# A change to a kernel

A Trainium2 kernel in raw Bass. Each change is traced through the code before it is run; then its result is given, and at the end why.

## The inputs

From the reference program:

~~~python
kernel_name = 'mk_early_fusion_embed_d1_tok_img512_r4_c27e4c'
~~~

The reference program's inputs, by name, type and shape:

~~~text
x: float32 [64, 3, 224, 224]
x_txt: int32 [64, 77]
L0_tok_W: float32 [128, 2352]
L0_tok_b: float32 [128]
L0_tok_class_token: float32 [1, 128]
L0_tok_pos_embed: float32 [65, 128]
L0_txt_p: float32 [1]
L0_attn_Wl: float32 [16, 128, 128]
L0_attn_bl: float32 [16, 128]
L0_attn_Wq: float32 [16, 128, 32]
L0_attn_Wk: float32 [16, 128, 32]
L0_attn_Wv: float32 [16, 128, 32]
L0_attn_Wo: float32 [128, 512]
L0_attn_bo: float32 [128]
L0_ffn_gate_w: float32 [16, 128]
L0_ffn_re_w1: float32 [16, 128, 512]
L0_ffn_re_b1: float32 [16, 512]
L0_ffn_re_w2: float32 [16, 512, 128]
L0_ffn_re_b2: float32 [16, 128]
L0_ffn_se_w1: float32 [2, 128, 512]
L0_ffn_se_b1: float32 [2, 512]
L0_ffn_se_w2: float32 [2, 512, 128]
L0_ffn_se_b2: float32 [2, 128]
~~~

## The kernel

This version passes the check below. Parts that the changes do not touch are left out, as marked.

~~~python
import concourse.bass as bass
from concourse import mybir
from contextlib import ExitStack
F32 = mybir.dt.float32
BF16 = mybir.dt.bfloat16
I32 = mybir.dt.int32
U32 = mybir.dt.uint32
ALU = mybir.AluOpType
ACT = mybir.ActivationFunctionType
AX = mybir.AxisListType
IMAGES, CHANNELS, SIDE = 64, 3, 224
GRID, PATCH = 8, 28
D = 128
PATCHES = GRID * GRID
# ... lines 15 to 21 stand in the diff
MAIN = 128
TAIL = SEQ - MAIN
EXPERTS, SHARED, HIDDEN, TOPK = 16, 2, 512, 4
ALL_EXPERTS = EXPERTS + SHARED
FB = HIDDEN // 128
TILES = TOKENS // 128
PASS = 2 * 128
PASSES = -(-TOKENS // PASS)
PADDED = PASSES * PASS
DISPATCHED = PADDED // 128
STEPS = 6
SLOT_TILES = -(-(TOKENS * TOPK // 128 + EXPERTS) // STEPS) * STEPS
# ... lines 34 to 37 left out
ROW = D + 1
MASKED = -1e30
LN_EPS = 1e-5
TREE_LEVELS = 6
def build(nc, x, x_txt, tok_W, tok_b, tok_cls, tok_pos, txt_p, Wl, bl, Wq, Wk, Wv, Wo, bo,
          gate_w, re_w1, re_b1, re_w2, re_b2, se_w1, se_b1, se_w2, se_b2, out):
    ctx = ExitStack()
    with ctx:
        def sb(name, shape, dt=F32):
            return ctx.enter_context(nc.sbuf_tensor(name, shape, dt))
        def sem(name):
            return ctx.enter_context(nc.semaphore(name))
        bank = [ctx.enter_context(nc.psum_tensor(f"bank{i}", [128, 512], F32)) for i in range(8)]
        hT = sb("hT", [D, PADDED])
# ... lines 52 to 58 stand in the diff
        centre = sb("centre", [128, 128])
        mean_of = sb("mean_of", [128, 128])
        eps_col = sb("eps_col", [128, 1])
        posT = sb("posT", [D, 1 + PATCHES])
        patch_b = sb("patch_b", [D, 1])
        poly = sb("poly", [D, 1])
        qkv_w = sb("qkv_w", [D, 3, HEADS, HD])
        qkv_b = sb("qkv_b", [128, 3 * QUADS])
        woT = sb("woT", [128, QUADS, D])
        out_b = sb("out_b", [D, 1])
        head_rows = sb("head_rows", [128, QH])
        gate_wT = sb("gate_wT", [D, EXPERTS])
        b1T = sb("b1T", [128, ALL_EXPERTS * FB])
        b2_rows = sb("b2_rows", [ALL_EXPERTS, D])
# ... lines 73 to 79 stand in the diff
        wqkv_sb = region[:, o:o + HEADS * 3 * HD].rearrange("p (h c d) -> p h c d", h=HEADS, c=3)
        o += HEADS * 3 * HD
        wo_sb = region[:, o:o + HEADS * HD]
        assert o + HEADS * HD <= W_ELEMS
        tokens_in, patchw_in, attnw_in, ffnb_in = (sem(n) for n in ("tokens_in", "patchw_in", "attnw_in", "ffnb_in"))
        pool_const = sem("pool_const")
        dve_const = sem("dve_const")
        zero_rows = sem("zero_rows")
        setup_mm = sem("setup_mm")
        setup_ev = sem("setup_ev")
        fold_mm = sem("fold_mm")
        fold_ev = sem("fold_ev")
        passed = sem("passed")
# ... lines 93 to 106 stand in the diff
        posc = sb("posc", [D, 2])
        def setup_loads(sp):
            sp.dma_start(tok_i[:, :], x_txt).then_inc(tokens_in, 16)
            sp.dma_start(p_row[:, :], txt_p.rearrange("(a n) -> a n", a=1)).then_inc(tokens_in, 16)
            sp.dma_start(w_raw, tok_W).then_inc(patchw_in, 16)
# ... lines 112 to 118 stand in the diff
            wo_sets = wo_sb.rearrange("p (c e a n) -> p c a e n", c=2, a=2, e=2)
            wo_quads = Wo.rearrange("p (c a e n) -> p c a e n", c=2, a=2, e=2)
# ... lines 121 to 123 left out
            sp.dma_start(bl_raw, bl).then_inc(attnw_in, 16)
            sp.dma_start(bo_col[:, :], bo.rearrange("(p a) -> p a", a=1)).then_inc(attnw_in, 16)
            sp.dma_start(gate_raw, gate_w).then_inc(ffnb_in, 16)
            sp.dma_start(b1_raw[0:EXPERTS * FB, :], re_b1.rearrange("e (f p) -> (e f) p", p=128)).then_inc(ffnb_in, 16)
            sp.dma_start(b1_raw[EXPERTS * FB:ALL_EXPERTS * FB, :],
                         se_b1.rearrange("e (f p) -> (e f) p", p=128)).then_inc(ffnb_in, 16)
# ... lines 130 to 135 stand in the diff
                                    base=0, pattern=[[-1, 128]], channel_multiplier=1).then_inc(pool_const, 1)
            nc.gpsimd.memset(mean_of[:, :], 1.0 / D).then_inc(pool_const, 1)
            nc.gpsimd.memset(eps_col[:, :], LN_EPS).then_inc(pool_const, 1)
            pool.wait_ge(pool_const, 4)
# ... lines 140 to 170 stand in the diff
                                            wqkv_sb[:, 4 * j + k, :, :], start=True, stop=True)
                last.then_inc(fold_mm, 1)
# ... lines 173 to 179 stand in the diff
                    if c == 2:
                        g, q = 2 * (g // 2) + q // 2, 2 * (g % 2) + q % 2
                    last = nc.tensor.matmul(bank[5][32 * q:32 * q + 32, c * QUADS + g:c * QUADS + g + 1],
                                            wqkv_sb[:, h, c, :], blT[:, h:h + 1], start=True, stop=True)
            last.then_inc(fold_mm, 1)
            pe.wait_ge(fold_ev, QUADS + 2)
            for k in range(QUADS):
# ... lines 187 to 193 stand in the diff
            nc.vector.tensor_copy(poly_row[:, 1:2], p_row[:, :]).then_inc(dve_const, 1)
            n, done = 2, 2
            while n < D:
                dve.wait_ge(dve_const, done)
                nc.vector.tensor_tensor(poly_row[:, n:n + 1], poly_row[:, n // 2:n // 2 + 1],
                                        poly_row[:, n // 2:n // 2 + 1], ALU.mult).then_inc(dve_pow, 1)
                dve.wait_ge(dve_pow, done - 1)
                nc.vector.tensor_scalar(poly_row[:, n + 1:2 * n], poly_row[:, 1:n], poly_row[:, n:n + 1], None,
                                        ALU.mult).then_inc(dve_const, 1)
                n, done = 2 * n, done + 1
            dve.wait_ge(patchw_in, 64)
            nc.vector.tensor_tensor(clsT_src, cls_raw, pos_raw[0:1, :], ALU.mult).then_inc(dve_const, 1)
            nc.vector.memset(head_rows[:, :], 0.0).then_inc(dve_const, 1)
# ... lines 207 to 226 stand in the diff
                dve.wait_ge(fold_mm, j + 1)
                nc.vector.tensor_copy(qkv_w[:, :, QH * j:QH * j + QH, :],
                                      bank[j][:, 0:QH * 96].rearrange("p (h c d) -> p c h d", h=QH, c=3)).then_inc(fold_ev, 1)
            dve.wait_ge(fold_mm, QUADS + 1)
            nc.vector.tensor_copy(woT[:, :, :], bank[4][:, :].rearrange("p (k d) -> p k d", k=QUADS)).then_inc(fold_ev, 1)
            dve.wait_ge(fold_mm, QUADS + 2)
# ... lines 233 to 239 stand in the diff
        def carve(n, parts=128):
            a = work[0:parts, wk[0]:wk[0] + n]
            wk[0] += n
# ... lines 243 to 247 left out
        step = carve(TEXT, IMAGES)
# ... lines 249 to 256 left out
        HALF = 4
        TURNS_1 = IMAGES // (2 * HALF)
# ... lines 259 to 261 left out
        tree_bc = xT[0:TEXT, 0:IMAGES * TEXT].bitcast(BF16).rearrange("p (k b t) -> p k b t", k=2, t=TEXT)
# ... lines 263 to 273 left out
        def tree_rows_dve(dve):
            n = [0]
            def link(ins):
                n[0] += 1
                ins.then_inc(tree_row, 1)
# ... lines 279 to 283 left out
            link(nc.vector.tensor_scalar(step, push, 2.0, -1.0, ALU.mult, ALU.add))
            link(nc.vector.memset(qlen[:, 0:1], 2.0))
            link(nc.vector.tensor_tensor_scan(qlen[:, 1:], step[:, 1:], ones_row[:, 1:], 2.0, ALU.add, ALU.max))
# ... lines 287 to 302 left out
            assert n[0] == TREE_ROW, n[0]
        TREE_ROW = 21
        def tree_sp(sp):
# ... lines 306 to 308 left out
            for k in range(2):
                src = tree_dram[k:k + 1, :, :].rearrange("k b t -> k (b t)").to_broadcast([TEXT, IMAGES * TEXT])
                sp.dma_start(xT[0:TEXT, 0:IMAGES * TEXT].bitcast(BF16)[:, k * IMAGES * TEXT:(k + 1) * IMAGES * TEXT],
                             src).then_inc(tree_in, 16)
# ... lines 313 to 318 stand in the diff
            last.then_inc(tree_colmm, 1)
            pe.wait_ge(tree_col, 2)
            with pe.Fori(0, TURNS_1) as i:
                patch_piece(pe, i, 0)
                for lv in range(TREE_LEVELS):
                    w = 2 << lv
                    lo, hi = (0, TEXT + w) if lv < TREE_LEVELS - 1 else (TEXT, TEXT + w)
                    for u in range(2):
                        if lv == 0:
                            pe.wait_ge(tree_start[u], 3 * (i + 1))
                            pe.wait_ge(tree_h[u], i + 1)
                        else:
                            pe.wait_ge(tree_ev[u], i * 11 + 2 * lv)
                            pe.wait_ge(tree_pw[u], i * 5 + lv)
                        for b in range(HALF):
                            last = nc.tensor.matmul(bank[2 * u][0:TEXT, b * (hi - lo):(b + 1) * (hi - lo)],
                                                    par_t[u][:, b, 0:TEXT], seq_t[u][:, b, lo:hi], start=True, stop=True)
                        if lv < TREE_LEVELS - 1:
                            for b in range(HALF):
# ... lines 338 to 345 stand in the diff
                        last = nc.tensor.matmul(bank[2 * u + 1][:, b * TEXT:(b + 1) * TEXT], seq_t[u][:, b, TEXT:TEXT + D],
                                                identb[0:TEXT, 0:TEXT], start=True, stop=True)
                    last.then_inc(tree_mm[u], 1)
        hT_img = hT[:, 0:TOKENS].rearrange("p (b s) -> p b s", s=SEQ)
        def tree_dve(dve):
# ... lines 351 to 354 left out
            dve.wait_ge(tree_col, 1)
            nc.vector.tensor_copy(lr_cols, tree_cols[:, 2:4, :].rearrange("p k b -> p b k")).then_inc(tree_col, 1)
# ... lines 357 to 365 stand in the diff
                for u in range(2):
                    b0 = i * (2 * HALF) + u * HALF
# ... lines 368 to 374 left out
                for lv in range(TREE_LEVELS):
                    w = 2 << lv
                    for u in range(2):
                        dve.wait_ge(tree_mm[u], i * 7 + lv + 1)
                        if lv < TREE_LEVELS - 1:
                            src = bank[2 * u][0:TEXT, 0:HALF * (TEXT + w)].rearrange("p (b c) -> p b c", b=HALF)
                            nc.vector.tensor_copy(seq_t[u][:, :, 0:TEXT], src[:, :, 0:TEXT]).then_inc(tree_ev[u], 1)
                            nc.vector.tensor_copy(seq_t[u][:, :, TEXT + w:TEXT + 2 * w],
                                                  src[:, :, TEXT:TEXT + w]).then_inc(tree_ev[u], 1)
# ... lines 384 to 392 stand in the diff
                if more:
                    spread_x(nc.vector, dve, i, PIECES + 2)
# ... lines 395 to 399 left out
                                            posc[:, 1:2], None, ALU.mult).then_inc(tree_h[u], 1)
            with dve.Fori(0, TURNS_1 - 1) as i:
# ... lines 402 to 421 stand in the diff
        CHUNKS = IMAGES // CHUNK_IMAGES
        assert CHUNKS // 2 == TURNS_1
        CP = CHUNK_IMAGES * PATCHES
# ... lines 425 to 475 stand in the diff
            dve.sem_inc(patch_ev[0], 1)
            dve.sem_inc(patch_ev[1], 1)
            nc.vector.tensor_copy(hT_img[:, :, 0:1].rearrange("p b s -> p (b s)"),
                                  posc[:, 0:1].to_broadcast([D, IMAGES])).then_inc(cls_done, 1)
        def patch_out(dve, i, u):
            dve.wait_ge(piece_mm, i * PIECES + (RING + (u + 1) * (PIECES // 2)))
            nc.vector.scalar_tensor_tensor(
                hT_img[:, bass.ds(i * (2 * CHUNK_IMAGES) + u * CHUNK_IMAGES, CHUNK_IMAGES), 1:1 + PATCHES],
                bank[4 + u][:, 0:CP].rearrange("p (b t) -> p b t", b=CHUNK_IMAGES), patch_b[:, :],
                posT[:, 1:1 + PATCHES].unsqueeze(1).to_broadcast([D, CHUNK_IMAGES, PATCHES]),
# ... lines 486 to 489 left out
        fill = region[:, 0:FT * ROW].rearrange("p (j c) -> p j c", c=ROW)
        fill_ready, fill_out = sem("fill_ready"), sem("fill_out")
        SPARE = 128 * FT
        def fill_pool(pool):
            pool.wait_ge(piece_mm, RING + PIECES * TURNS_1)
            nc.gpsimd.memset(fill, 0.0).then_inc(fill_ready, 1)
            pool.wait_ge(fill_ready, 1)
            nc.gpsimd.iota(fill.bitcast(I32)[:, :, D], pattern=[[1, FT]], base=ASSIGNED,
# ... lines 498 to 505 left out
        UNITS = -(-TOKENS // LW)
        LGROUPS = 4
        PER = UNITS // LGROUPS
        norm_sems = [sem(f"ln_{n}") for n in ("centred", "copied", "squared", "var", "sd", "rs", "spread", "done")]
        class Norm:
            def __init__(self, index):
                self.units, self.groups = index * UNITS, index * LGROUPS
                self.over = self.units + UNITS
                self.centred, self.copied, self.squared, self.var, self.sd, self.rs, self.spread, self.done = norm_sems
                self.sq = [work[:, u * LW:(u + 1) * LW] for u in range(3)]
                self.sdev = work[:, 3 * LW:3 * LW + TILES]
                self.rstd = work[:, 3 * LW + TILES:3 * LW + 2 * TILES]
            def cols(self, k):
                return slice(k * LW, min(k * LW + LW, TOKENS))
# ... lines 520 to 544 left out
            def pe_spread(self, pe, c):
                pe.wait_ge(self.rs, self.groups + c + 1)
                for k in self.group(c):
                    if k >= 2:
                        pe.wait_ge(self.done, self.units + k - 1)
# ... lines 550 to 559 left out
            def act(self, act):
                for c in range(LGROUPS):
                    for k in self.group(c):
                        act.wait_ge(self.centred, self.units + k + 1)
                        n = len(self.tiles(k)) * 128
                        nc.scalar.copy(xT[:, self.cols(k)], bank[k % 2][:, 0:n]).then_inc(self.copied, 1)
# ... lines 566 to 575 left out
            def dve(self, dve):
                for c in range(LGROUPS):
# ... lines 578 to 580 left out
                    for k in self.group(c):
                        dve.wait_ge(self.spread, self.units + k + 1)
                        x = xT[:, self.cols(k)]
                        nc.vector.tensor_tensor(x, x, bank[(3, 7)[k % 2]][:, 0:len(self.tiles(k)) * 128], ALU.mult).then_inc(self.done, 1)
        norm1 = Norm(0)
        norm2 = Norm(1)
        assert LGROUPS * PER == UNITS
        wk[0] = 0
# ... lines 589 to 592 left out
        v_main = [carve(HEADS * HD) for _ in range(2)]
        v_tail = carve(QUADS * HD)
        v_own = carve(HEADS * HD).rearrange("p (r j d) -> p r j d", r=SETS, j=OWN)
        nmax, rsum, rinv = (carve(HEADS) for _ in range(3))
# ... lines 597 to 601 left out
        q_tail = carve(HEADS * BLOCK).rearrange("p (g h s) -> p g h s", g=QUADS, h=QH)
        parity = carve(2)
        assert wk[0] <= 9600, wk[0]
        QZ_AT = W_ELEMS - HEADS * SEQ - 2 * QUADS * MAIN
        k_own = region[:, QZ_AT:QZ_AT + 2 * QUADS * MAIN].rearrange("p (g e s) -> p g e s", g=QUADS, e=2)
        probsT = region[:, W_ELEMS - HEADS * SEQ:].rearrange("p (r j s) -> p r j s", r=SETS, j=OWN)
# ... lines 608 to 611 left out
        pad_ready = sem("pad_ready")
# ... lines 613 to 621 left out
        def at(i, u, per, c):
# ... lines 623 to 632 stand in the diff
            pool.wait_ge(mask_ready, 2)
# ... lines 634 to 641 left out
        def qk_fill(pe, u, j):
            for k in range(3 * j, min(3 * j + 3, 8)):
                c, g = divmod(k, QUADS)
                last = nc.tensor.matmul(bank[6 + j % 2][:, (k - 3 * j) * SEQ:(k - 3 * j + 1) * SEQ],
                                        qkv_w[:, c, QH * g:QH * g + QH, :], xs[:, u, 0:SEQ], start=True, stop=True)
# ... lines 647 to 654 left out
        def st_fill(pe, u):
            for p in range(2):
                nc.tensor.matmul(bank[6 + p][:, 0:2 * SEQ], identb[:, :], mask_tail[:, :, :], start=True, stop=False)
                for k in range(2):
                    for a in range(2):
                        last = nc.tensor.matmul(bank[6 + p][64 * a:64 * a + 64, k * SEQ:(k + 1) * SEQ],
                                                q_tail[:, 2 * p + a, 2 * k:2 * k + 2, :],
                                                qk[u][:, QUADS + 2 * p + a, :], start=False, stop=(k == 1))
# ... lines 663 to 665 left out
        def s_fill(pe, u):
            for g in range(QUADS):
# ... lines 668 to 677 left out
        def attn_pe(pe):
            pe.wait_ge(mask_dma, MASK_DMA)
            pe.wait_ge(fold_ev, FOLD_EV)
# ... lines 681 to 688 left out
            pe.wait_ge(pad_ready, PADS)
# ... lines 690 to 705 left out
            with pe.Fori(0, IMAGES // 2) as i:
                for u in range(2):
                    w = 1 - u
                    def t_fill(r):
                        if r < SETS - 1:
                            pe.wait_ge(norm_done, at(i, u, HEADS - OWN, OWN * r + OWN))
# ... lines 712 to 739 left out
                    settle(pe)
                    f_tail_fill()
                    pe.wait_ge(qk_ev, at(i, u, 3, 6))
                    settle(pe)
# ... lines 744 to 749 left out
                    settle(pe)
# ... lines 751 to 761 left out
                    settle(pe)
# ... lines 763 to 771 left out
                                                start=(r == 0), stop=(r == SETS - 1))
# ... lines 773 to 779 stand in the diff
            def spread(u):
                nc.gpsimd.tensor_tensor(q_tail[:, :, :, 0:TAIL],
                                        qk[u][:, 0:QUADS, MAIN:SEQ].unsqueeze(2).to_broadcast([128, QUADS, QH, TAIL]),
                                        head_rows[:, :].unsqueeze(1).unsqueeze(3).to_broadcast([128, QUADS, QH, TAIL]), ALU.mult).then_inc(qt_ready, 1)
            def own_keys(u):
                for e in range(2):
                    nc.gpsimd.tensor_scalar(k_own[:, :, e, :], qk[u][:, QUADS:, 0:MAIN], parity[:, e:e + 1], 0.0,
# ... lines 787 to 795 left out
            def norm(r):
                for j in range(OWN):
# ... lines 798 to 803 stand in the diff
            nc.gpsimd.memset(xs[:, :, SEQ:], 0.0).then_inc(pad_ready, 1)
            nc.gpsimd.memset(q_tail[:, :, :, TAIL:], 0.0).then_inc(pad_ready, 1)
            nc.gpsimd.memset(probsT_t[:, :, 0:MAIN], 0.0).then_inc(pad_ready, 1)
            nc.gpsimd.memset(probs_t[:, :, SEQ:], 0.0).then_inc(pad_ready, 1)
            pool.wait_ge(dve_const, SETUP_ROWS)
            nc.gpsimd.tensor_tensor(parity, head_rows[:, 0:2], head_rows[:, 2:4], ALU.add).then_inc(pad_ready, 1)
            pool.wait_ge(pad_ready, PADS)
# ... lines 811 to 820 left out
            with pool.Fori(0, IMAGES // 2) as i:
                for u in range(2):
                    w = 1 - u
                    pool.wait_ge(rinv_done, at(i, u, 4, 1))
                    settle(pool)
                    norm(0)
                    pool.wait_ge(qk_ev, at(i, u, 3, 3 + 2))
                    settle(pool)
                    spread(w)
                    pool.wait_ge(rinv_done, at(i, u, 4, 2))
                    settle(pool)
                    norm(1)
                    pool.wait_ge(rinv_done, at(i, u, 4, 3))
                    settle(pool)
                    norm(2)
                    pool.wait_ge(qk_ev, at(i, u, 3, 3 + 3))
                    settle(pool)
                    own_keys(w)
                    pool.wait_ge(v_mm, at(i, u, 2, 2 + 2))
                    settle(pool)
                    stage(w, bass.ds(i * (2 * SEQ) + (u + 3) * SEQ, SEQ))
                    pool.wait_ge(v_ev, at(i, u, 2, 2 + 2))
                    settle(pool)
                    own_values()
                    pool.wait_ge(rinvt_done, at(i, u, 1, 2))
                    settle(pool)
                    norm_tail()
        def attn_act(act):
            def v_evac(u):
                nc.scalar.copy(v_main[u], bank[7][:, :]).then_inc(v_ev, 1)
            def v_tail_evac():
                nc.scalar.copy(v_tail, bank[6][:, 0:SETS * HD]).then_inc(v_ev, 1)
# ... lines 853 to 861 left out
            act.wait_ge(pad_ready, PADS)
# ... lines 863 to 889 left out
        def attn_dve(dve):
# ... lines 891 to 910 left out
            def image(i, u, first):
# ... lines 912 to 916 left out
                def inverse(r):
                    dve.wait_ge(exp_done, at(i, u, HEADS, OWN * r + OWN))
# ... lines 919 to 974 left out
        def weights_sp(sp):
            sp.wait_ge(piece_mm, RING + PIECES * TURNS_1)
            sp.wait_ge(fold_mm, QUADS + 3)
# ... lines 978 to 988 left out
        wk[0] = 9600 - KEEP
# ... lines 990 to 996 left out
        before = carve(64).bitcast(BF16)
        ones_b = carve(64).bitcast(BF16)
        assert wk[0] <= 9600, wk[0]
        wk[0] = 0
# ... lines 1001 to 1023 left out
        def norm2_gate_pe(pe):
            t = 0
            def logits_of(c):
                nonlocal t
                pe.wait_ge(norm2.done, norm2.units + (c + 1) * PER)
                while t < min(2 * (c + 1) * PER, TILES):
                    j, n = divmod(t, GB)
                    ins = nc.tensor.matmul(bank[4 + j][:, n * EXPERTS:(n + 1) * EXPERTS],
                                           xT[:, t * 128:(t + 1) * 128], gate_wT[:, :], start=True, stop=True)
                    t += 1
                    if t % GB == 0 or t == TILES:
                        ins.then_inc(gate_mm, 1)
# ... lines 1036 to 1072 left out
        def gate_dve(dve):
            n = [0]
            def link(ins):
                n[0] += 1
                ins.then_inc(gate_v, 1)
# ... lines 1078 to 1158 left out
        wk[0] = 0
# ... lines 1160 to 1169 left out
        def shared_act(act):
            act.wait_ge(gate_done, 1)
            with act.Fori(0, PASSES // 2) as i:
                for v in range(2):
                    act.wait_ge(sh_mm, i * (2 * HIDDENS) + (v + 1) * HIDDENS)
                    nc.scalar.copy(x_pass[v], xT[:, bass.ds(i * (2 * PASS) + v * PASS, PASS)]).then_inc(pass_in, 1)
                    for e in range(SHARED):
                        for k in range(FB):
                            act.wait_ge(sh_mm, i * (2 * HIDDENS) + (v * HIDDENS + e * FB + k + 1 + 2 * HIDDENS))
                            if k == 0:
                                act.wait_ge(sh_out, i * (2 * SHARED) + (v * SHARED + e + 1))
                            nc.scalar.activation(act_s[e][:, k, :], bank[k][:, 0:PASS], ACT.Gelu,
                                                 bias=b1T[:, (EXPERTS + e) * FB + k:(EXPERTS + e) * FB + k + 1]).then_inc(sh_act, 1)
        def shared_pe(pe):
            pe.wait_ge(early_w, EARLY_W)
            with pe.Fori(0, PASSES // 2) as i:
                for v in range(2):
                    pe.wait_ge(pass_in, i * 2 + v + 1)
                    for a in range(2):
                        pe.wait_ge(send_row[a], i * 6 + (3 * v + 3))
                        nc.tensor.transpose(bank[6 + a][:, 0:128], x_pass[v][:, a * 128:(a + 1) * 128], ident[:, :]).then_inc(turn_mm[a], 1)
                    for e in range(SHARED):
                        for k in range(FB):
                            pe.wait_ge(sh_act, i * (2 * HIDDENS) + (v * HIDDENS + e * FB + k + 1))
# ... lines 1194 to 1196 left out
                    for e in range(SHARED):
                        for k in range(FB):
                            pe.wait_ge(sh_act, i * (2 * HIDDENS) + (v * HIDDENS + e * FB + k + 1 + FB))
# ... lines 1200 to 1202 left out
        def shared_dve(dve):
            dve.sem_inc(sh_mm, 2 * HIDDENS)
            dve.sem_inc(sh_act, FB)
# ... lines 1206 to 1209 left out
            def turn(i, first):
                for v in range(2):
                    for a in range(2):
# ... lines 1213 to 1216 left out
                        nc.vector.tensor_copy(send[a][:, :, 0:D], bank[6 + a][:, 0:128].unsqueeze(1).to_broadcast([128, TOPK, D])).then_inc(send_row[a], 1)
                        nc.vector.tensor_copy(send[a].bitcast(I32)[:, :, D:ROW].rearrange("p k c -> p c k"), row_of[:, tile, :]).then_inc(send_row[a], 1)
# ... lines 1219 to 1270 left out
        def routed_pe(pe):
            def turn(c, got):
                pe.wait_ge(slot_in[c % STEPS], got)
                nc.tensor.transpose(bank[c % 2][:, 0:128], slot_x[c % STEPS][:, 0:D], ident[:, :]).then_inc(turned, 1)
# ... lines 1275 to 1284 left out
            with pe.Fori(0, TURNS) as i:
                for u in range(STEPS):
# ... lines 1287 to 1290 left out
                    pe.wait_ge(r_act, i * (STEPS * FB) + (u * FB + FB))
                    hidden(u + 1)
                    pe.wait_ge(r_ev, i * STEPS + u + 1)
                    for k in range(FB):
                        pe.wait_ge(r_act, i * (STEPS * FB) + (u * FB + k + 1 + FB))
# ... lines 1296 to 1306 left out
        def routed_dve(dve):
            dve.sem_inc(r_act, FB)
# ... lines 1309 to 1314 left out
            def output_of(r):
                nc.vector.tensor_copy(y_row[r], bank[4 + r % 2][:, 0:D]).then_inc(r_ev, 1)
# ... lines 1317 to 1322 left out
            def steps(i, first):
                for u in range(STEPS):
# ... lines 1325 to 1333 left out
                    nc.vector.tensor_copy(y_to[u], slot_x[u].bitcast(U32)[:, D:ROW]).then_inc(to_ready, 1)
# ... lines 1335 to 1348 left out
        ZR, OR = 3, 4
# ... lines 1350 to 1359 left out
        def final_pe(pe):
# ... lines 1361 to 1368 left out
            pe.wait_ge(r_act, FB * (SLOT_TILES + 1))
# ... lines 1370 to 1381 left out
        def final_act(act):
            act.wait_ge(comb_const, 2)
            for j in range(CGROUPS):
# ... lines 1385 to 1388 left out
                nc.scalar.copy(combT[j % 2][0:EXPERTS, 0:m], bank[2 + j % 2][0:EXPERTS, 0:m]).then_inc(comb_ev, 1)
        y_step = sem("y_step")
        def final_dve(dve):
# ... lines 1392 to 1396 left out
            done = 0
            for j in range(CGROUPS):
# ... lines 1399 to 1402 left out
                for k in range(TOPK):
                    if k:
                        dve.wait_ge(y_step, done)
                    for t in group(j):
# ... lines 1407 to 1409 left out
                        ins = nc.vector.scalar_tensor_tensor(o, z_in[j % ZR][:, a, k, :], top_w[:, t, k:k + 1], base, ALU.mult, ALU.add)
                        if k < TOPK - 1:
                            ins.then_inc(y_step, 1)
                            done += 1
                ins.then_inc(y_add, 1)
# ... lines 1415 to 1432 left out
                sp.wait_ge(y_out[r], 16 * (-(-(CGROUPS - r) // OR)))
        block = ctx.enter_context(nc.Block())
# ... lines 1435 to 1450 stand in the diff
            gate_pool(pool)
# ... lines 1452 to 1465 left out
        def _(dve):
            setup_dve_rows(dve)
# ... lines 1468 to 1473 stand in the diff
            norm2.dve(dve)
# ... lines 1475 to 1480 left out
        def _(pe):
            setup_pe(pe)
            tree_pe(pe)
            for u in range(2):
# ... lines 1485 to 1490 stand in the diff
            norm2_gate_pe(pe)
# ... lines 1492 to 1499 left out
def kernel(**inputs):
# ... lines 1501 to 1510 left out
    args.append(nc.dram_tensor("out_0_dram", (IMAGES, SEQ, D), _mybir.dt.float32, kind="ExternalOutput").ap())
# ... lines 1512 to 1514 left out
~~~

## The check

Each version is built for the chip and then run in the instruction-level simulator with its race detector on. The run must end, and the outputs must be finite and agree with the reference within bounds. A version can fail by a data race, a semaphore race, a deadlock, NaN or inf, wrong values, a read of memory that it has not written, or a refusal by the build. The simulator fills memory that was never written with NaN and refuses most reads of bytes that still belong to an earlier tile.

## Change 1, to the kernel above

~~~diff
--- before.py
+++ after.py
@@ -15,7 +15,8 @@
 TEXT = 77
 SEQ = 1 + PATCHES + TEXT
 TOKENS = IMAGES * SEQ
-ROWS = CHANNELS * PATCH
+STRIP = 32
+PATCH_STEPS = CHANNELS * PATCH * PATCH // (4 * PATCH)
 END_TOKEN = 2
 HEADS, HD = 16, 32
 QUADS, QH = 4, 4
@@ -52,7 +53,7 @@
         xT = sb("xT", [D, TOKENS + 3 * SEQ])
         EW = 2 * HIDDEN + FB
         W_ELEMS = ALL_EXPERTS * EW
-        patch_wT = xT[:, 5000:5000 + PATCH * D].rearrange("r (k d) -> r k d", k=PATCH)
+        patch_wT = xT[:, 5000:5000 + PATCH_STEPS * D].rearrange("r (k d) -> r k d", k=PATCH_STEPS)
         region = sb("region", [128, W_ELEMS])
         ident = sb("ident", [128, 128])
         identb = sb("identb", [128, 128], BF16)
@@ -73,7 +74,7 @@
         work = sb("work", [128, 9600])
         CHUNK_IMAGES = 4
         XT = CHUNK_IMAGES * GRID * SIDE
-        x_tile = [region[0:ROWS, u * XT:(u + 1) * XT] for u in range(2)]
+        x_tile = [region[0:CHANNELS * STRIP, u * XT:(u + 1) * XT] for u in range(2)]
         o = 2 * XT
         wl_sb = region[:, o:o + HEADS * D].rearrange("p (h i) -> p h i", h=HEADS)
         o += HEADS * D
@@ -93,14 +94,16 @@
         def settle(eng):
             eng.sem_inc(passed, 1)
         w_raw = hT[:, 0:CHANNELS * PATCH * PATCH]
-        small = hT[:, 2400:2400 + 1024]
+        w_over = hT[:, CHANNELS * PATCH * PATCH:CHANNELS * PATCH * PATCH + 128]
+        small = hT[:, 2560:2560 + 384]
         pos_raw = small[0:1 + PATCHES, 0:128]
         cls_raw = small[0:1, 128:256]
-        bl_raw = small[0:HEADS, 256:384]
-        gate_raw = small[0:EXPERTS, 384:512]
-        b1_raw = small[0:ALL_EXPERTS * FB, 512:640]
-        blT = small[:, 768:784]
-        clsT_src = small[0:1, 800:928]
+        clsT_src = small[0:1, 256:384]
+        late = work[:, 9600 - 400:9600]
+        bl_raw = late[0:HEADS, 0:128]
+        gate_raw = late[0:EXPERTS, 128:256]
+        b1_raw = late[0:ALL_EXPERTS * FB, 256:384]
+        blT = late[:, 384:400]
         bo_col = sb("bo_col", [D, 1])
         p_row = sb("p_row", [1, 1])
         poly_row = sb("poly_row", [1, D])
@@ -112,7 +115,7 @@
             sp.dma_start(pos_raw, tok_pos).then_inc(patchw_in, 16)
             sp.dma_start(cls_raw, tok_cls).then_inc(patchw_in, 16)
             sp.dma_start(patch_b[:, :], tok_b.rearrange("(p a) -> p a", a=1)).then_inc(patchw_in, 16)
-            patch_first_sp(sp)
+        def fold_loads(sp):
             sp.dma_start(wl_sb, Wl.rearrange("h o i -> o h i")).then_inc(attnw_in, 16)
             for c, w in enumerate((Wq, Wk, Wv)):
                 sp.dma_start(wqkv_sb[:, :, c, :], w.rearrange("h i d -> i h d")).then_inc(attnw_in, 16)
@@ -130,6 +133,10 @@
             sp.dma_start(b2_rows[0:EXPERTS, :], re_b2).then_inc(ffnb_in, 16)
             sp.dma_start(b2_rows[EXPERTS:ALL_EXPERTS, :], se_b2).then_inc(ffnb_in, 16)
         def setup_pool(pool):
+            nc.gpsimd.memset(w_over, 0.0).then_inc(zero_rows, 1)
+            pool.wait_ge(zero_rows, 1)
+            nc.gpsimd.memset(x_tile[0], 0.0).then_inc(zero_rows, 1)
+            pool.wait_ge(zero_rows, 2)
             nc.gpsimd.memset(ident[:, :], 0.0).then_inc(pool_const, 1)
             pool.wait_ge(pool_const, 1)
             nc.gpsimd.affine_select(out=ident[:, :], in_=ident[:, :], compare_op=ALU.not_equal, fill=1.0,
@@ -140,31 +147,32 @@
             nc.gpsimd.tensor_copy(identb[:, :], ident[:, :]).then_inc(pool_const, 1)
             nc.gpsimd.tensor_tensor(centre[:, :], ident[:, :], mean_of[:, :], ALU.subtract).then_inc(pool_const, 1)
             pool.wait_ge(pool_const, POOL_CONST)
-            nc.gpsimd.memset(xT[64:128, 5000:5000 + PATCH * D], 0.0).then_inc(zero_rows, 1)
-            pool.wait_ge(zero_rows, 1)
-            for n in range(RING - 1):
-                nc.gpsimd.memset(xk_at[n][64:128, :], 0.0).then_inc(zero_rows, 1)
-                pool.wait_ge(zero_rows, n + 2)
+            nc.gpsimd.memset(x_tile[1], 0.0).then_inc(zero_rows, 1)
+            pool.wait_ge(zero_rows, 3)
         POOL_CONST = 6
-        W_BANKS = PATCH // 4
+        W_BANKS = -(-PATCH_STEPS // 4)
         def setup_pe(pe):
             pe.wait_ge(pool_const, POOL_CONST)
             pe.wait_ge(patchw_in, 64)
-            wv = w_raw.rearrange("p (r c) -> p c r", c=PATCH)
+            pe.wait_ge(zero_rows, 1)
             for j in range(W_BANKS):
-                for k in range(4):
-                    last = nc.tensor.transpose(bank[j][0:ROWS, k * 128:(k + 1) * 128], wv[:, 4 * j + k, :], ident[:, :])
+                for k in range(min(4, PATCH_STEPS - 4 * j)):
+                    step = 4 * j + k
+                    for q in range(4):
+                        lo = q * PATCH * PATCH + step if q < 3 else step // 7 * PATCH * PATCH + PATCH_STEPS + step % 7
+                        last = nc.tensor.matmul(bank[j][q * STRIP:(q + 1) * STRIP, k * 128:(k + 1) * 128],
+                                                hT[:, lo:lo + (STRIP - 1) * PATCH + 1:PATCH], ident[:, :], start=True, stop=True)
                 last.then_inc(setup_mm, 1)
             pe.wait_ge(dve_const, SETUP_ROWS)
             nc.tensor.transpose(bank[7][:, 0:65], pos_raw, ident[0:65, 0:65])
             nc.tensor.transpose(bank[7][:, 65:66], clsT_src, ident[0:1, 0:1])
-            nc.tensor.transpose(bank[7][:, 66:67], poly_row[:, :], ident[0:1, 0:1])
+            nc.tensor.transpose(bank[7][:, 66:67], poly_row[:, :], ident[0:1, 0:1]).then_inc(setup_mm, 1)
+        def fold_pe(pe):
             pe.wait_ge(attnw_in, 160)
             nc.tensor.transpose(bank[7][:, 68:84], bl_raw, ident[0:HEADS, 0:HEADS])
             pe.wait_ge(ffnb_in, 80)
             nc.tensor.transpose(bank[7][:, 84:100], gate_raw, ident[0:EXPERTS, 0:EXPERTS])
             nc.tensor.transpose(bank[7][:, 100:172], b1_raw, ident[0:ALL_EXPERTS * FB, 0:ALL_EXPERTS * FB]).then_inc(setup_mm, 1)
-            pe.wait_ge(setup_ev, W_BANKS)
             for j in range(QUADS):
                 for k in range(QH):
                     last = nc.tensor.matmul(bank[j][:, k * 96:(k + 1) * 96], wl_sb[:, 4 * j + k, :],
@@ -173,7 +181,7 @@
             for k in range(QUADS):
                 last = nc.tensor.transpose(bank[4][:, k * 128:(k + 1) * 128], wo_sb[:, k * 128:(k + 1) * 128], ident[:, :])
             last.then_inc(fold_mm, 1)
-            pe.wait_ge(setup_ev, W_BANKS + 1)
+            pe.wait_ge(setup_ev, W_BANKS + 3)
             for c in range(3):
                 for h in range(HEADS):
                     g, q = divmod(h, QH)
@@ -187,7 +195,7 @@
                 last = nc.tensor.matmul(bank[6][:, 0:1], woT[:, k, :], qkv_b[:, 2 * QUADS + k:2 * QUADS + k + 1],
                                         start=(k == 0), stop=(k == QUADS - 1))
             last.then_inc(fold_mm, 1)
-        SETUP_ROWS = 16
+        SETUP_ROWS = 15
         def setup_dve_rows(dve):
             dve.wait_ge(tokens_in, 32)
             nc.vector.memset(poly_row[:, 0:1], 1.0).then_inc(dve_const, 1)
@@ -207,20 +215,22 @@
             dve.wait_ge(dve_const, done + 2)
             for h in range(QH):
                 nc.vector.memset(head_rows[32 * h:32 * h + 32, h:h + 1], 1.0).then_inc(dve_const, 1)
-            nc.vector.memset(xT[:, TOKENS:], 0.0).then_inc(dve_const, 1)
             nc.vector.memset(hT[:, TOKENS:], 0.0).then_inc(dve_const, 1)
-            assert done + 4 + QH == SETUP_ROWS, done
+            assert done + 3 + QH == SETUP_ROWS, done
         dve_pow = sem("dve_pow")
         def setup_dve(dve):
             dve.wait_ge(zero_rows, 1)
             for j in range(W_BANKS):
                 dve.wait_ge(setup_mm, j + 1)
-                nc.vector.tensor_copy(patch_wT[0:ROWS, 4 * j:4 * j + 4, :],
-                                      bank[j][0:ROWS, :].rearrange("p (k d) -> p k d", k=4)).then_inc(setup_ev, 1)
+                n = min(4, PATCH_STEPS - 4 * j)
+                nc.vector.tensor_copy(patch_wT[:, 4 * j:4 * j + n, :],
+                                      bank[j][:, 0:n * 128].rearrange("p (k d) -> p k d", k=n)).then_inc(setup_ev, 1)
             dve.wait_ge(setup_mm, W_BANKS + 1)
-            nc.vector.tensor_copy(blT, bank[7][:, 68:84]).then_inc(setup_ev, 1)
             nc.vector.tensor_copy(posT[:, :], bank[7][:, 0:65]).then_inc(setup_ev, 1)
             nc.vector.tensor_copy(posc[:, :], bank[7][:, 65:67]).then_inc(setup_ev, 1)
+        def fold_dve(dve):
+            dve.wait_ge(setup_mm, W_BANKS + 2)
+            nc.vector.tensor_copy(blT, bank[7][:, 68:84]).then_inc(setup_ev, 1)
             nc.vector.tensor_copy(gate_wT[:, :], bank[7][:, 84:100]).then_inc(setup_ev, 1)
             nc.vector.tensor_copy(b1T[:, :], bank[7][:, 100:172]).then_inc(setup_ev, 1)
             for j in range(QUADS):
@@ -233,7 +243,7 @@
             nc.vector.tensor_copy(qkv_b[:, :], bank[5][:, 0:3 * QUADS]).then_inc(fold_ev, 1)
             dve.wait_ge(fold_mm, QUADS + 3)
             nc.vector.tensor_tensor(out_b[:, :], bank[6][:, 0:1], bo_col[:, :], ALU.add).then_inc(fold_ev, 1)
-        SETUP_EV = W_BANKS + 5
+        SETUP_EV = W_BANKS + 2
         FOLD_EV = QUADS + 3
         tok_i = sb("tok_i", [IMAGES, TEXT], I32)
         wk = [0]
@@ -313,6 +323,7 @@
         def tree_pe(pe):
             pe.wait_ge(pool_const, POOL_CONST)
             pe.wait_ge(tree_row, TREE_ROW)
+            pe.wait_ge(setup_ev, SETUP_EV)
             for k in range(4):
                 last = nc.tensor.transpose(bank[0][0:TEXT, k * IMAGES:(k + 1) * IMAGES], tree_rows[:, k, :],
                                            ident[0:IMAGES, 0:IMAGES])
@@ -338,8 +349,8 @@
                                 last = nc.tensor.matmul(bank[2 * u + 1][0:TEXT, b * TEXT:(b + 1) * TEXT],
                                                         seq_t[u][:, b, 0:TEXT], par_t[u][:, b, 0:TEXT], start=True, stop=True)
                         last.then_inc(tree_mm[u], 1)
-                    patch_piece(pe, i, lv + 1)
-                patch_piece(pe, i, TREE_LEVELS + 1)
+                    if lv < TREE_LEVELS - 1:
+                        patch_piece(pe, i, lv + 1)
                 for u in range(2):
                     pe.wait_ge(tree_ev[u], i * 11 + 11)
                     for b in range(HALF):
@@ -357,9 +368,7 @@
             dve.wait_ge(tree_col, 2)
             dve.wait_ge(tree_in, 32)
             dve.wait_ge(setup_ev, SETUP_EV)
-            dve.wait_ge(fold_ev, FOLD_EV)
             patch_dve(dve)
-            dve.wait_ge(zero_rows, RING)
             for p in (0, 2):
                 spread_x(nc.vector, dve, 0, p)
             def turn(i, more):
@@ -384,9 +393,9 @@
                         else:
                             src = bank[2 * u][0:TEXT, 0:HALF * w].rearrange("p (b c) -> p b c", b=HALF)
                             nc.vector.tensor_copy(seq_t[u][:, :, TEXT + w:TEXT + 2 * w], src).then_inc(tree_ev[u], 1)
-                    if lv in (0, 2):
-                        spread_x(nc.vector, dve, i, 4 + lv)
-                    if lv == 4:
+                    if lv == 1:
+                        spread_x(nc.vector, dve, i, 4)
+                    if lv == 3:
                         patch_out(dve, i, 0)
                         if more:
                             spread_x(nc.vector, dve, i, PIECES)
@@ -402,20 +411,17 @@
                 turn(i, True)
             turn(TURNS_1 - 1, False)
         def tree_act(act):
-            act.wait_ge(zero_rows, RING + 1)
-            for p in (1, 3):
-                spread_x(nc.scalar, act, 0, p)
+            spread_x(nc.scalar, act, 0, 1)
             def turn(i, more):
                 for lv in range(TREE_LEVELS - 1):
                     for u in range(2):
                         act.wait_ge(tree_mm[u], i * 7 + lv + 1)
                         nc.scalar.copy(par_t[u][:, :, 0:TEXT],
                                        bank[2 * u + 1][0:TEXT, 0:HALF * TEXT].rearrange("p (b t) -> p b t", b=HALF)).then_inc(tree_pw[u], 1)
-                    if lv in (1, 3):
-                        spread_x(nc.scalar, act, i, 4 + lv)
+                    if lv in (0, 2):
+                        spread_x(nc.scalar, act, i, 3 + lv)
                 if more:
                     spread_x(nc.scalar, act, i, PIECES + 1)
-                    spread_x(nc.scalar, act, i, PIECES + 3)
             with act.Fori(0, TURNS_1 - 1) as i:
                 turn(i, True)
             turn(TURNS_1 - 1, False)
@@ -425,51 +431,76 @@
         x_in = [sem(f"x_in{u}") for u in range(2)]
         patch_ev = [sem(f"patch_ev{u}") for u in range(2)]
         x_v = x.rearrange("b c (g r) w -> b c r g w", r=PATCH)
-        PIECES = 8
-        KP = 2 * PATCH // PIECES
-        RING = 4
-        xk_at = (work[:, wk[0]:wk[0] + KP * CP], work[:, wk[0] + KP * CP:wk[0] + 2 * KP * CP],
-                 work[:, wk[0] + 2 * KP * CP:wk[0] + 3 * KP * CP], region[:, 2 * XT:2 * XT + KP * CP])
+        KP = 7
+        HALF_PIECES = PATCH_STEPS // KP
+        PIECES = 2 * HALF_PIECES
+        RING = 3
+        XK = KP * CP
+        xk_at = [work[:, wk[0] + r * XK:wk[0] + (r + 1) * XK] for r in range(RING)]
         x_k = [a.rearrange("r (k n) -> r k n", k=KP) for a in xk_at]
-        assert wk[0] + 3 * KP * CP <= 9600
-        xk_dve, xk_act, piece_mm = sem("xk_dve"), sem("xk_act"), sem("piece_mm")
+        assert wk[0] + 3 * XK <= 9600 - 400
+        xk_dve, xk_act, xk_pool, piece_mm = sem("xk_dve"), sem("xk_act"), sem("xk_pool"), sem("piece_mm")
+        def piece_free(eng, i, p):
+            eng.wait_ge(x_in[p % PIECES // HALF_PIECES], (i + p // PIECES + 1) * (16 * CHANNELS * CHUNK_IMAGES))
+            eng.wait_ge(piece_mm, i * PIECES + (p + 1))
         def spread_x(engine, eng, i, p):
             n = p % PIECES
-            u, k = divmod(n * KP, PATCH)
-            turn = i + p // PIECES
-            eng.wait_ge(x_in[u], (turn + 1) * (16 * CHANNELS * CHUNK_IMAGES))
-            eng.wait_ge(piece_mm, i * PIECES + (p + 1))
-            xv = x_tile[u].rearrange("r (n k) -> r k n", k=PATCH)[:, k:k + KP, :]
+            u, c = divmod(n, HALF_PIECES)
+            piece_free(eng, i, p)
+            xv = x_tile[u].rearrange("r (n k) -> r k n", k=PATCH)[:, c * KP:(c + 1) * KP, :]
             if n % 2 == 0:
-                engine.tensor_copy(x_k[n % RING][0:ROWS, :, :], xv).then_inc(xk_dve, 1)
+                engine.tensor_copy(x_k[n % RING][0:CHANNELS * STRIP, :, :], xv).then_inc(xk_dve, 1)
             else:
-                engine.copy(x_k[n % RING][0:ROWS, :, :], xv).then_inc(xk_act, 1)
+                engine.copy(x_k[n % RING][0:CHANNELS * STRIP, :, :], xv).then_inc(xk_act, 1)
+        def patch_pool(pool):
+            def last_strip(i, p):
+                n = p % PIECES
+                u, c = divmod(n, HALF_PIECES)
+                piece_free(pool, i, p)
+                settle(pool)
+                xv = x_tile[u].rearrange("r (n k) -> r k n", k=PATCH)[c * STRIP:(c + 1) * STRIP, PATCH_STEPS:PATCH, :]
+                nc.gpsimd.tensor_copy(x_k[n % RING][CHANNELS * STRIP:, :, :], xv).then_inc(xk_pool, 1)
+                pool.wait_ge(xk_pool, i * PIECES + (p + 1))
+                settle(pool)
+            for p in range(RING):
+                last_strip(0, p)
+            with pool.Fori(0, TURNS_1 - 1) as i:
+                for p in range(RING, RING + PIECES):
+                    last_strip(i, p)
+            for p in range(RING, PIECES):
+                last_strip(TURNS_1 - 1, p)
         def load_x(sp, u, b0):
             for b in range(CHUNK_IMAGES):
                 for c in range(CHANNELS):
-                    sp.dma_start(x_tile[u][c * PATCH:(c + 1) * PATCH, b * GRID * SIDE:(b + 1) * GRID * SIDE],
+                    sp.dma_start(x_tile[u][c * STRIP:c * STRIP + PATCH, b * GRID * SIDE:(b + 1) * GRID * SIDE],
                                  x_v[bass.ds(b0 + b, 1), c, :, :, :]).then_inc(x_in[u], 16)
-        def patch_first_sp(sp):
-            for u in range(2):
-                load_x(sp, u, u * CHUNK_IMAGES)
+        def patch_first_sp(sp, u):
+            sp.wait_ge(zero_rows, u + 2)
+            load_x(sp, u, u * CHUNK_IMAGES)
         def patch_sp(sp):
             with sp.Fori(1, CHUNKS // 2) as i:
                 for u in range(2):
-                    sp.wait_ge(xk_dve, i * 4 + (2 * u - 2))
-                    sp.wait_ge(xk_act, i * 4 + (2 * u - 2))
+                    sp.wait_ge(xk_dve, i * 3 + (u - 1))
+                    settle(sp)
+                    sp.wait_ge(xk_act, i * 3 + (2 * u - 2))
+                    settle(sp)
+                    sp.wait_ge(xk_pool, i * PIECES + (HALF_PIECES * u - HALF_PIECES))
+                    settle(sp)
                     load_x(sp, u, i * (2 * CHUNK_IMAGES) + u * CHUNK_IMAGES)
         def patch_piece(pe, i, n):
-            u, k0 = divmod(n * KP, PATCH)
+            u, c = divmod(n, HALF_PIECES)
             if n % 2 == 0:
-                pe.wait_ge(xk_dve, i * (PIECES // 2) + (n // 2 + 1))
+                pe.wait_ge(xk_dve, i * HALF_PIECES + (n // 2 + 1))
             else:
-                pe.wait_ge(xk_act, i * (PIECES // 2) + (n // 2 + 1))
-            if k0 == 0:
+                pe.wait_ge(xk_act, i * HALF_PIECES + (n // 2 + 1))
+            pe.wait_ge(xk_pool, i * PIECES + (n + 1))
+            settle(pe)
+            if c == 0:
                 pe.wait_ge(patch_ev[u], i + 1)
                 settle(pe)
             for k in range(KP):
-                ins = nc.tensor.matmul(bank[4 + u][:, 0:CP], patch_wT[:, k0 + k, :], x_k[n % RING][:, k, :],
-                                       start=(k0 + k == 0), stop=(k0 + k == PATCH - 1))
+                ins = nc.tensor.matmul(bank[4 + u][:, 0:CP], patch_wT[:, c * KP + k, :], x_k[n % RING][:, k, :],
+                                       start=(c == 0 and k == 0), stop=(c == HALF_PIECES - 1 and k == KP - 1))
             ins.then_inc(piece_mm, 1)
         def patch_dve(dve):
             dve.sem_inc(piece_mm, RING)
@@ -623,10 +654,6 @@
             return i * (2 * per) + (u * per + c)
         def head_of(r, j):
             return QH * (2 * (r // 2) + j // 2) + 2 * (r % 2) + j % 2
-        def zero_last_pool(pool):
-            pool.wait_ge(fold_mm, QUADS + 3)
-            nc.gpsimd.memset(xk_at[RING - 1][64:128, :], 0.0).then_inc(zero_rows, 1)
-            pool.wait_ge(zero_rows, RING + 1)
         def attn_masks_pool(pool):
             nc.gpsimd.memset(mask_main[:, :, :], 0.0).then_inc(mask_ready, 1)
             nc.gpsimd.memset(mask_tail[:, :, :], 0.0).then_inc(mask_ready, 1)
@@ -773,7 +800,7 @@
                     last.then_inc(o_mm, 1)
                     pe.wait_ge(normt_done, at(i, u, 4, 4 + 4))
                     tt_fill(pe)
-        PADS = 5
+        PADS = 6
         def attn_pool(pool):
             def stage(u, at_col):
                 nc.gpsimd.tensor_copy(xs[:, u, 0:SEQ], xT[:, at_col]).then_inc(xs_ready, 1)
@@ -798,6 +825,7 @@
                     n = OWN * r + j
                     p = probs[r][:, j * MAIN:(j + 1) * MAIN]
                     nc.gpsimd.tensor_scalar(p, p, rinv[:, n:n + 1], 0.0, ALU.mult, ALU.add).then_inc(norm_done, 1)
+            nc.gpsimd.memset(xT[:, TOKENS:], 0.0).then_inc(pad_ready, 1)
             pool.wait_ge(norm1.done, norm1.over)
             stage(0, slice(0, SEQ))
             stage(1, slice(SEQ, 2 * SEQ))
@@ -1435,16 +1463,19 @@
         @block.sync
         def _(sp):
             setup_loads(sp)
+            patch_first_sp(sp, 0)
             tree_sp(sp)
+            patch_first_sp(sp, 1)
             patch_sp(sp)
+            fold_loads(sp)
             weights_sp(sp)
             routed_sp(sp)
             final_sp(sp)
         @block.gpsimd
         def _(pool):
             setup_pool(pool)
-            zero_last_pool(pool)
             attn_masks_pool(pool)
+            patch_pool(pool)
             fill_pool(pool)
             norm1.pool(pool)
             attn_pool(pool)
@@ -1468,6 +1499,7 @@
             tree_rows_dve(dve)
             setup_dve(dve)
             tree_dve(dve)
+            fold_dve(dve)
             dve.wait_ge(cls_done, 1)
             norm1.dve(dve)
             attn_dve(dve)
@@ -1485,6 +1517,8 @@
                 pe.wait_ge(tree_h[u], IMAGES // (2 * HALF) + 1)
                 pe.wait_ge(patch_ev[u], CHUNKS // 2 + 1)
             pe.wait_ge(cls_done, 1)
+            fold_pe(pe)
+            pe.wait_ge(fold_ev, FOLD_EV)
             norm1.pe(pe)
             attn_pe(pe)
             pe.wait_ge(resid, IMAGES + 1)
~~~

### Trace

1. Hunks in order.
- Constants: STRIP=32; PATCH_STEPS=2352/112=21.
- `patch_wT`: xT columns 5000:7688, all 128 rows.
- `x_tile`: 96 rows of region, XT=7168.
- hT staging: `w_over` 2352:2480, `small` 2560:2944; bl, gate, b1 and blT go to `late`, work 9200:9600.
- SP: setup loads split, with `fold_loads` after `patch_sp`; first image loads move around `tree_sp`.
- Pool: zero fills of `w_over` and x_tile; `zero_last_pool` removed; `patch_pool` added.
- PE/DVE setup: strided matmuls into banks 0 to 5; fold parts move behind the tree.
- Tree: 6 pieces per turn, ring of 3, new `xk_pool`.
- Attention: the xT tail memset moves to Pool, PADS=6.

2. Weight slices. `hT[:, lo:lo + (STRIP - 1) * PATCH + 1:PATCH]` takes 32 columns at stride 28. For q=2, step 20, lo=1588 and the last column is 2456. For q=3, step 20, lo=1568+21+6=1595 and the last column is 2463. Both are below 2480, and 2352:2480 is zeroed before `pe.wait_ge(zero_rows, 1)`. The DMA part is covered by `patchw_in` 64, from four loads.

3. Are rows 28 to 31 of a strip wrong? For q=0 they hold finite weights of channel 1. They multiply rows 28 to 31 of x_tile, zeroed by Pool and never touched by `x_tile[u][c * STRIP:c * STRIP + PATCH, ...]`, so they add zero. Strip 3 at step s holds channel s//7, column 21+s%7. Pool copies `[c * STRIP:(c + 1) * STRIP, PATCH_STEPS:PATCH, :]`, channel c and columns 21 to 27, as 7 steps. Together 63 of 84 and 21 of 84 channel-column pairs are covered once. The arithmetic is right.

4. Setup matmuls in PSUM. Each writes one quadrant, start partition 32q, 128 columns; `start=True` clears only that bank × quadrant's bits. The Trainium skill's PSUM page states that clearing removes bits, not data, so earlier k columns stay. Nothing accumulates. The last bank has n=1, and DVE copies just 128 columns. Banks 0 to 5 each have one copy after `setup_mm`.

5. Counts. setup_ev: 6 bank copies, posT, posc = 8 = SETUP_EV. Then blT 9, gate_wT 10, b1T 11; PE waits `W_BANKS + 3`=9 for blT. setup_mm reaches 7 in setup and 8 in fold. dve_const: 8 after the power loop, then cls, head_rows, four ones, hT tail = 15. PADS: xT tail, xs, q_tail, probsT_t, probs_t, parity = 6. fold_ev: 4+1+1+1=7.

6. Can tree matmuls overwrite bank 0 while setup copies it? New `pe.wait_ge(setup_ev, SETUP_EV)` stops this. Banks 4 and 5 are covered by the same wait.

7. Ring. Piece g=6i+p needs piece g-3 finished: piece_mm = 3+(g-2) = g+1, exactly `i * PIECES + (p + 1)`. Since 6 is a multiple of 3, slots n%3 agree with global order. First trip: DVE fills 0 and 2, ACT 1, Pool strips 0 to 2, all on the initial 3.

8. Deadlock trial, turn i. PE runs piece 0, lv0, piece 1, lv1, up to lv4, piece 5, lv5.
- ACT spread 3 after lv0 needs piece 0, already issued.
- DVE spread 4 after lv1 needs piece 1, ahead of lv1.
- ACT spread 5 after lv2 needs piece 2.
- DVE at lv3: patch_out 0 needs pieces 0 to 2; spread 6 needs piece 3, ahead of lv3, whose ACT copy came after lv0.
- ACT spread 7 after lv4 needs piece 4, ahead of lv4.
- DVE spread 8 after lv5 needs piece 5.
Each request points backwards. Pool proceeds 0 to 2, then 3 to 8 per trip for i=0 to 6, then 3 to 5 at i=7: 48 strips. Its self-wait i*6+p+1 equals the running count. No cycle.

9. Reload of x_tile. For i=1, u=0: xk_dve≥2 (pieces 0, 2), xk_act≥1, xk_pool≥3. For u=1: 3, 3, 6. For i=7: 20, 19, 39 and 21, 21, 42, matching six pieces per completed turn. All three readers are awaited. x_in advances 12×16=192 per turn, and the next batch is issued only after the readers passed the previous 192. `load_x` first waits for zero_rows 2 or 3, so memset and DMA are ordered.

10. Is the Pool copy from partitions 0, 32 or 64 to 96 legal? Both sides use SBUF, 32 partitions and quadrant starts, and the partition is in dim 0. The Trainium skill's GPSIMD page warns that consecutive Pool instructions do not synchronise cores; here the memset is waited for with `pool.wait_ge(zero_rows, 3)` and the image through x_in. Writes go to rows 96 to 127 while DVE/ACT write 0 to 95. PE waits for the engine's count and `xk_pool`. The Trainium skill does not say that a shifted partition start is refused.

11. Late fold: do its banks clash with tree readers? PE waits tree_h 9, patch_ev 9 and cls_done before `fold_pe`. ACT's last bank read was already awaited through tree_pw at lv5. Bank 7's setup readers finished by setup_ev 8. `pe.wait_ge(fold_ev, FOLD_EV)` then protects banks 0 to 6 before norm1; the bank 7 copies precede those DVE increments in strict FIFO. Fold DMAs total 160 and 80 on unchanged counts.

12. Memory under the late loads. wl, wqkv and wo lie at region 14336:18432, above both x_tiles; the old fourth ring slot is gone. `late` lies above the ring by `assert wk[0] + 3 * XK <= 9600 - 400`, with 3*XK=5376. The value of wk[0] depends on omitted carves, so that assert cannot be evaluated here. norm1 uses low work columns; attention pads come after `norm1.done`.

13. Removed `pool.wait_ge(fold_mm, QUADS + 3)`. fill_pool still waits for piece_mm 51, hence all x_tile reads. FT is in omitted lines; 36352 assignments in 300 tiles of 128 leave 2048 spare rows, and the fill likely stays far below column 14336. Mask storage is also omitted. It was written beside the tree before, so it cannot share x_tile or the old fourth ring slot. weights_sp keeps its own fold wait.

14. hT reuse: tree outputs overwrite w_raw and small only after DVE passed setup_mm 7, which follows the PE reads. The xT tail memset precedes Pool's stage reads, and norms stop at TOKENS.

15. No fault emerges. The riskiest new access is Pool's strip copy beside image reloading, closed by the `sp.wait_ge(xk_pool, ...)` of 6i-3 and 6i and by PE's `xk_pool` wait. Remaining doubt is the unseen carve total and mask placement. The forecast is a pass.

Verdict before the run: it passes the check (chance of passing: 82 in 100).

### Result

The version passed the check. It also gave the right result on a Trainium2 chip.

## Why change 1 passed

A near version failed with a data race:

~~~text
RaceCondition: Single-core race (core 0)
WRITE(work) without proper synchronization with prior op READ(work) which is PE instruction #184, but this WRITE is only synchronized with PE instructions through #144.
Prior Instruction I-4042 :  PE Matmult out=[dt.float32@bank5_set:[[512, 128], [1, 256]]] in=[dt.float32@work_set+2534:[[9600, 128], [1, 256]], dt.float32@xT_set+5896:[[9514, 128], [1, 128]]] start_tensor_calc=False stop_tensor_calc=False tile_size=(128, 128) tile_position=(0, 0) 
Current Instruction I-585 :  PL TensorCopy out=[dt.float32@work_set+924134:[[9600, 32], [1, 1792]]] in=[dt.float32@region_set+21:[[18504, 32], [1, 7], [28, 256]]]  update:S[xk_pool]++1
~~~

From that version to this one:

~~~diff
--- before.py
+++ after.py
@@ -394,5 +394,5 @@
                             src = bank[2 * u][0:TEXT, 0:HALF * w].rearrange("p (b c) -> p b c", b=HALF)
                             nc.vector.tensor_copy(seq_t[u][:, :, TEXT + w:TEXT + 2 * w], src).then_inc(tree_ev[u], 1)
-                    if lv == 0:
+                    if lv == 1:
                         spread_x(nc.vector, dve, i, 4)
                     if lv == 3:
@@ -412,6 +412,5 @@
             turn(TURNS_1 - 1, False)
         def tree_act(act):
-            for p in (1, 3):
-                spread_x(nc.scalar, act, 0, p)
+            spread_x(nc.scalar, act, 0, 1)
             def turn(i, more):
                 for lv in range(TREE_LEVELS - 1):
@@ -420,10 +419,8 @@
                         nc.scalar.copy(par_t[u][:, :, 0:TEXT],
                                        bank[2 * u + 1][0:TEXT, 0:HALF * TEXT].rearrange("p (b t) -> p b t", b=HALF)).then_inc(tree_pw[u], 1)
-                    if lv == 1:
-                        spread_x(nc.scalar, act, i, 5)
-                    if lv == 4 and more:
-                        spread_x(nc.scalar, act, i, PIECES + 1)
+                    if lv in (0, 2):
+                        spread_x(nc.scalar, act, i, 3 + lv)
                 if more:
-                    spread_x(nc.scalar, act, i, PIECES + 3)
+                    spread_x(nc.scalar, act, i, PIECES + 1)
             with act.Fori(0, TURNS_1 - 1) as i:
                 turn(i, True)
@@ -438,8 +435,7 @@
         HALF_PIECES = PATCH_STEPS // KP
         PIECES = 2 * HALF_PIECES
-        RING = 4
+        RING = 3
         XK = KP * CP
-        xk_at = (work[:, wk[0]:wk[0] + XK], work[:, wk[0] + XK:wk[0] + 2 * XK], work[:, wk[0] + 2 * XK:wk[0] + 3 * XK],
-                 xT[:, 5000 + PATCH_STEPS * D:5000 + PATCH_STEPS * D + XK])
+        xk_at = [work[:, wk[0] + r * XK:wk[0] + (r + 1) * XK] for r in range(RING)]
         x_k = [a.rearrange("r (k n) -> r k n", k=KP) for a in xk_at]
         assert wk[0] + 3 * XK <= 9600 - 400
~~~

`piece_free` waits `piece_mm >= i * PIECES + (p + 1)`, and `patch_dve` starts the count at RING. It therefore proves only that the piece RING places earlier is finished. The slot is chosen by `n % RING` with `n = p % PIECES`, which restarts every turn. Guard and slot name the same piece only when RING divides PIECES: `RING = 3` divides 6, so piece g reuses the slot of g-3 across turns too.

The near version had `RING = 4`. Its slots run 0,1,2,3,0,1, then 0 again. At p=6 the wait asks for 6i+7; less the initial 4, pieces through 6i+2 are done. But slot 0 was last filled by piece 6i+4.

The message names that pair. I-4042 reads `work_set+2534` into bank5 with weights at 5896 = 5000 + 7*128, so u=1, c=1, n=4. I-585 writes 924134 = 96*9600 + 2534 from `region_set+21`, so u=0, c=0, n=0: the same slot's last strip. PE was covered through #144, not #184. This rule comes from the code, confirmed by the message. The other edits refit the schedule to three slots.

The trace in hindsight. Step 7 decided it: "Since 6 is a multiple of 3, slots n%3 agree with global order", with the guard counted as g+1. That is the property the near version lacked. No step that the pass rests on is false. In step 12 "attention pads come after `norm1.done`" is too broad: one of the six, `nc.gpsimd.memset(xT[:, TOKENS:], 0.0)`, stands before `pool.wait_ge(norm1.done, norm1.over)`; it lies outside `work`, in columns that the norms do not touch. Step 12 left the carve total open; slot 0 at column 2534 in the near message gives 2534 + 5376 = 7910, below 9200. Step 13 rested on left-out lines for FT and the masks. Its argument did not cover the fold inputs in the rest of region 14336:18432, now loaded after the masks are written; the clean run, on the chip too, shows no harmful overlap. The 160 in step 11 also used left-out loads.

To carry over. When a ring's depth or the piece count per turn changes and slots are picked by the in-turn index modulo the depth, check that the depth divides the pieces per turn, or that the guard names the slot's true last reader across the turn boundary.
